# A change to a kernel

A Trainium2 kernel in raw Bass. Each change is traced through the code before it is run; then its result is given, and at the end why.

## The inputs

From the reference program:

~~~python
kernel_name = 'mk_xattn_ffn_d1_seqx_r2_40f416'
~~~

The reference program's inputs, by name, type and shape:

~~~text
x: float32 [4, 1024, 1024]
ctx_2048: float32 [4, 1024, 1024]
L0_xattn_gamma: float32 []
L0_ffn_U: float32 [8, 1024, 64]
L0_ffn_V: float32 [8, 64, 1024]
L0_ffn_W1: float32 [1024, 1024]
L0_ffn_b1: float32 [1024]
L0_ffn_W2: float32 [1024, 8]
L0_ffn_b2: float32 [8]
~~~

## The kernel

This version passes the check below. Parts that the changes do not touch are left out, as marked.

~~~python
from contextlib import ExitStack
import concourse.bass as bass
from concourse import mybir
F32 = mybir.dt.float32
F32R = mybir.dt.float32r
ALU = mybir.AluOpType
ACT = mybir.ActivationFunctionType
AX_X = mybir.AxisListType.X
P = 128
BANK = 512
FIRST = 4
EPS = 1e-5
class SbufMap:
    def __init__(self, nc, offset):
        self.nc, self.at = nc, offset
    def tensor(self, name, shape, dtype=F32):
        size = 4
        for n in shape[1:]:
            size *= n
        got = self.nc.alloc_sbuf_tensor_at(name, shape, dtype, offset=self.at)
        self.at += (size + 31) // 32 * 32
        assert self.at <= self.nc.sbuf_usable_end, name
        return got
def as_f32(tile):
    return tile.bitcast(F32)
def interleave(big, small, lead, rate):
# ... lines 27 to 29 left out
    while big or small:
        order += small[:rate]
        del small[:rate]
# ... lines 33 to 59 stand in the diff
    for b in range(4):
        under = SbufMap(nc, place.at)
# ... lines 62 to 64 left out
    q_hi, q_lo, k_hi, k_lo = ([place.tensor(f"{name}0", [P, L], F32R)] for name in ("q_hi", "q_lo", "k_hi", "k_lo"))
    for name, tiles in (("q_hi", q_hi), ("q_lo", q_lo), ("k_hi", k_hi), ("k_lo", k_lo)):
# ... lines 67 to 70 left out
    q32 = place.tensor("q32", [P, L])
    v_raw = place.tensor("v_raw", [P, JB, P])
    assert place.at == shared["nt_at"] + 8 * L * 4
# ... lines 74 to 83 stand in the diff
    first_rstd = [place.tensor(f"first_rstd{k}", [P, 1]) for k in range(FIRST)]
    first_neg_mean = [place.tensor(f"first_neg_mean{k}", [P, 1]) for k in range(FIRST)]
    first_shift = [place.tensor(f"first_shift{k}", [P, 1]) for k in range(FIRST)]
    gamma_col = place.tensor("gamma_col", [P, 1])
    stats = [place.tensor(f"stats{b}", [P, 12]) for b in range(2)]
    mean_var = [place.tensor(f"mean_var{b}", [P, 2]) for b in range(2)]
# ... lines 90 to 99 left out
    scores, attended = shared["scores"], shared["attended"]
# ... lines 101 to 107 stand in the diff
    s_negmean = sem("s_negmean")
    s_q32, s_qhi, s_qlo = sem("s_q32"), sem("s_qhi"), sem("s_qlo")
# ... lines 110 to 112 left out
    s_pthi, s_ptlo = sem("s_pthi"), sem("s_ptlo")
# ... lines 114 to 122 stand in the diff
    s_f_n = [sem(f"s_f_n{k}") for k in range(FIRST)]
    s_turn, s_hi, s_lo = shared["s_turn"], shared["s_hi"], shared["s_lo"]
    first_n = shared["first_n"]
# ... lines 126 to 128 left out
    def quarter_in(h, n, j, parity, lag):
        back = (j - lag) // JB
        at = (j - lag) % JB
        if isinstance(h, int) and h + back < 0 or isinstance(h, int) and h + back >= heads:
            return None
# ... lines 134 to 142 stand in the diff
        slot(heads - 1, (heads - 1) * JB, 1, False, True)
        return heads, heads * JB
    def sync(sp):
        def rows_of(h):
            return bass.ts(h, P)
        def load_x(h):
            sp.dma_start(x_raw[:], x[rows_of(h), :]).then_inc(s_x_in, 16)
        def load_k(h):
            sp.dma_start(k_raw[:], ctx[rows_of(h), :]).then_inc(s_k_in, 16)
# ... lines 152 to 154 left out
        def load_v_native(h, parity):
# ... lines 156 to 163 stand in the diff
            for pair in range(2):
# ... lines 165 to 168 left out
        def send_gain(h, half):
            sp.wait_ge(s_gain, h * 2 + half + 1)
            sp.dma_start(scratch[bass.ds(h * 2 + half, 1), :].rearrange("a (p j) -> (a p) j", p=P),
# ... lines 172 to 186 stand in the diff
            known = isinstance(h, int)
            if not first:
                gather(h - 1, n - JB, 1, 1 - parity)
# ... lines 190 to 205 stand in the diff
        load_v(0)
        for tile, dram in shared["loads"]:
            sp.dma_start(tile, dram).then_inc(s_pre, 16)
# ... lines 209 to 212 left out
        load_v_native(0, 0)
# ... lines 214 to 239 stand in the diff
            nc.gpsimd.tensor_tensor(q_scale[b][:], var_scaled[b][:], minus_half[:], ALU.pow).then_inc(s_qscale, 1)
            pool.wait_ge(s_negmean, h + 1)
            pool.wait_ge(s_qscale, h + 1)
            nc.gpsimd.tensor_tensor(q_shift[b][:], neg_mean[b][:], q_scale[b][:], ALU.mult).then_inc(s_qshift, 1)
        def low_keys(h, b):
            pool.wait_ge(s_khi, h + 1)
            nc.gpsimd.tensor_tensor(k_lo[b][:], k_raw[:], as_f32(k_hi[b][:]), ALU.subtract).then_inc(s_klo, 1)
# ... lines 247 to 255 stand in the diff
            count, half, q, _, parity = quarter
            keys = slice(*QUARTER_KEYS[q])
            pool.wait_ge(s_pthi, count + 1)
            nc.gpsimd.tensor_tensor(pt_lo[2 * parity + half][:, :, keys, :], pt[2 * parity + half][:, :, keys, :],
# ... lines 260 to 270 stand in the diff
            pool.wait_ge(s_f_rstd, k + 1)
# ... lines 272 to 290 stand in the diff
                    first_factor(0)
        nc.gpsimd.memset(minus_half[:], -0.5).then_inc(s_const, 1)
        nc.gpsimd.memset(shared["zero_col"][:], 0.0).then_inc(s_const, 1)
        nc.gpsimd.memset(ident[:], 0.0).then_inc(s_const, 1)
        pool.wait_ge(s_const, 3)
        nc.gpsimd.affine_select(out=ident[:], in_=ident[:], compare_op=ALU.not_equal, fill=1.0, base=0,
                                pattern=[[-1, P]], channel_multiplier=1).then_inc(s_const, 1)
# ... lines 298 to 300 left out
        for j in range(JB):
# ... lines 302 to 319 stand in the diff
        def high_probs(quarter):
            if quarter is None:
                return
            count, half, q, head, parity = quarter
            if q == 0:
                act.wait_ge(s_gather[half], head * GATHERS + GATHERS)
            if not (isinstance(head, int) and head < 1):
                act.wait_ge(s_pv, count - (JB - 1))
            nc.scalar.activation(hi[half][q][:], pt[2 * parity + half][:, :, slice(*QUARTER_KEYS[q]), :],
                                 ACT.Copy).then_inc(s_pthi, 1)
        def load_x(h):
            act.dma_start(x_raw[:], x[rows_of(h), :]).then_inc(s_x_in, 16)
        def load_k(h):
            act.dma_start(k_raw[:], ctx[rows_of(h), :]).then_inc(s_k_in, 16)
        def load_v(h):
            act.dma_start(v_raw[:, 0:SPLIT, :], ctx_t[rows_of(h), 0:SPLIT * P].rearrange("p (b d) -> p b d", d=P)
                         ).then_inc(s_v_in, 16)
# ... lines 337 to 345 stand in the diff
                act.wait_ge(s_blocks, s - 1)
            nc.scalar.activation(probs[j % 2][:], scores[j % 2][:], ACT.Exp, bias=neg_max[:, j:j + 1],
                                 accum_out=row_sum[b][:, j:j + 1]).then_inc(s_exp, 1)
        def queries(h, b):
            act.wait_ge(s_qshift, h + 1)
            if not (isinstance(h, int) and h == 0):
                act.wait_ge(s_qlo, h)
# ... lines 353 to 383 left out
        def slot(h, n, parity, first, last):
            known = isinstance(h, int)
            more = not (known and h + 2 >= heads)
            for j in range(JB):
# ... lines 388 to 403 left out
                if j == 5 and more:
                    act.wait_ge(s_q32, h + 2)
                    load_x(h + 2)
                if j == 5 and not first:
# ... lines 408 to 421 stand in the diff
                if last and j == 7:
# ... lines 423 to 427 left out
        def first_high(u):
            act.wait_ge(s_turn, u + 1)
            nc.scalar.activation(shared["nt_hi"][first_place(u)], first_turned[u % 2], ACT.Copy).then_inc(s_hi, 1)
        for j in range(4):
            high_probs(quarter_in(h, n, j, 0, HIGH_LAG))
            if j == 1:
                normalise_first(1)
# ... lines 435 to 446 stand in the diff
            if not (isinstance(s, int) and s < 2):
                pe.wait_ge(s_exp, s - 1)
            queries = slice(j * P, (j + 1) * P)
            for i, (q, k) in enumerate(((q_hi, k_hi), (q_hi, k_lo), (q_lo, k_hi))):
                if j == 0 and i == 0:
                    pe.wait_ge(s_qhi, h + 1)
# ... lines 453 to 457 left out
                for c in range(2):
                    last = mm(scores[j % 2][:, c * BANK:(c + 1) * BANK], q[b][:, queries],
                              k[b][:, c * BANK:(c + 1) * BANK], start=(i == 0), stop=(i == 2))
            last.then_inc(s_scores, 1)
        def attended_products(quarter):
# ... lines 463 to 465 left out
            at = 2 * b + half
            pe.wait_ge(s_ptlo, count + 1)
            if q == 0:
                if half == 0:
# ... lines 470 to 476 stand in the diff
                    v = v_lo if i == 2 else v_hi
                    moved = pt_lo[at][:, :, key, :] if i == 1 else hi[half][q][:, :, key - first_key, :]
# ... lines 479 to 482 left out
            ins.then_inc(s_pv, 1)
# ... lines 484 to 496 left out
        pe.wait_ge(s_const, 4)
        h, n = over_heads(pe, slot)
        for j in range(JB):
            attended_products(quarter_in(h, n, j, 0, LAG))
# ... lines 501 to 515 stand in the diff
            nc.vector.tensor_reduce(neg_max[:, j:j + 1], scores[j % 2][:], AX_X, ALU.max,
# ... lines 517 to 523 left out
        def statistics(h, b, c):
            if c == 0:
                dve.wait_ge(s_x_in, h * 16 + 16)
            nc.vector.bn_stats(stats[b][:, 6 * c:6 * c + 6],
                               x_raw[:, c * BANK:(c + 1) * BANK]).then_inc(s_stat, 1)
        def variance(h, b):
            nc.vector.bn_aggr(mean_var[b][:], stats[b][:]).then_inc(s_stats, 1)
            dve.wait_ge(s_stats, h + 1)
            nc.vector.tensor_scalar(neg_mean[b][:], mean_var[b][:, 0:1], -1.0, None, ALU.mult).then_inc(s_negmean, 1)
            nc.vector.tensor_scalar(var_scaled[b][:], mean_var[b][:, 1:2], EPS, float(P),
                                    ALU.add, ALU.mult).then_inc(s_var, 1)
        def inverse_sums(h, half, b):
# ... lines 536 to 541 stand in the diff
                nc.vector.bn_stats(stats[k % 2][:, 6 * c:6 * c + 6],
                                   first_n[k][:, c * BANK:(c + 1) * BANK]).then_inc(s_f_stat, 1)
            dve.wait_ge(s_f_stat, 2 * k + 2)
            nc.vector.bn_aggr(first_mean_var[k][:], stats[k % 2][:]).then_inc(s_f_stats, 1)
            dve.wait_ge(s_f_stats, k + 1)
            nc.vector.tensor_scalar(first_neg_mean[k][:], first_mean_var[k][:, 0:1], -1.0, None,
                                    ALU.mult).then_inc(s_f_var, 1)
            nc.vector.tensor_scalar(first_var_eps[k][:], first_mean_var[k][:, 1:2], EPS, None,
                                    ALU.add).then_inc(s_f_var, 1)
        def low_first(u):
            dve.wait_ge(s_hi, u + 1)
            at = first_place(u)
# ... lines 554 to 560 stand in the diff
                    dve.wait_ge(s_stat, h * 2 + 4)
                if j == 0 and not first:
# ... lines 563 to 570 stand in the diff
                    inverse_sums(h, 0, parity)
                if j in (0, 1) and not last:
# ... lines 573 to 603 stand in the diff
    groups = tiles // GT
    KB = D // P
    E = shared["w2_raw"].shape[2]
# ... lines 607 to 612 left out
    w2_both = shared["w2_both"]
    w2_raw, b1_col, b2_row = shared["w2_raw"], shared["b1_col"], shared["b2_row"]
    place = SbufMap(nc, shared["end"])
    home = shared["first_n"]
# ... lines 617 to 622 left out
    low, after = SbufMap(nc, place.at), SbufMap(nc, place.at)
    hidden = [place.tensor(f"hidden{b}", [P, BANK]) for b in range(2)]
# ... lines 625 to 637 stand in the diff
    logit_part = place.tensor("logit_part", [P, GT, E])
    logits = place.tensor("logits", [P, GT, E])
# ... lines 640 to 645 left out
    assert place.at <= shared["top_at"]
    work, lt_ps, l_ps, y_ps = (shared[name] for name in ("work", "lt_ps", "l_ps", "y_ps"))
# ... lines 648 to 654 stand in the diff
    s_squares, s_nhi, s_nlo = sem("s_squares"), sem("s_nhi"), sem("s_nlo")
# ... lines 656 to 665 left out
    s_y, s_yadd = [sem(f"s_y{b}") for b in range(2)], sem("s_yadd")
# ... lines 667 to 674 left out
    def gathered(k):
# ... lines 676 to 684 stand in the diff
    v_ready = len(chunks)
    chunks += [(u_raw[:, k, :], u_hi[:, k, :], u_lo[:, k, :]) for k in range(RB)]
    def chunks_at(e):
        return range(2 * e + 1, min(2 * e + 3, len(chunks)))
    def weights_loaded(eng, n):
        if n == 0:
            eng.wait_ge(shared["s_w1_low"], 16 * len(shared["w1_low_loads"]))
        if n in shared["w1_high_firsts"]:
            eng.wait_ge(shared["s_w1_high"][shared["w1_high_firsts"].index(n)], 16)
        if n == KB:
            eng.wait_ge(shared["s_v_all"], 16 * len(shared["v_loads"]))
        if n == v_ready:
# ... lines 697 to 703 stand in the diff
                sp.wait_ge(s_out[b], g * 32 + (i // 4) * 16)
            sp.dma_start(result[b][:], x1[bass.ts(g * GT + i // 2, P), i % 2 * BANK:(i % 2 + 1) * BANK]
                         ).then_inc(s_res[b], 16)
# ... lines 707 to 718 left out
        def spread_alpha(g, r):
# ... lines 720 to 723 left out
            for e in range(2):
                sp.dma_start(alpha_wide[r % 2][64 * e:64 * e + 64, :],
                             alphas[bass.ds(g * E + (2 * r + e), 1), :].rearrange("a n -> (a n)")
# ... lines 727 to 746 stand in the diff
            for r in range(RB):
                spread_alpha(g, r)
            store(g, 0)
            for i in range(1, 5):
                if not last and i < 3:
                    gather(g, i + 1)
                store(g, i)
# ... lines 754 to 760 stand in the diff
            sp.wait_ge(s_out[b], groups * 32)
    def gpsimd(pool):
# ... lines 763 to 788 stand in the diff
                                 bias=b1_col[:, e:e + 1]).then_inc(s_relu, 1)
            act.wait_ge(s_relu, g * KB + (e + 1))
            nc.scalar.activation(ht_hi[e % 2][:], hidden[e % 2][:], ACT.Copy).then_inc(s_hhi, 1)
        def high_gated(g, r):
            act.wait_ge(s_gated, g * RB + (r + 1))
            nc.scalar.activation(gt_hi[:, r, :], gated[:, r, :], ACT.Copy).then_inc(s_ghi, 1)
        def high_n(g, k):
            if k == 0:
                act.wait_ge(s_v, g * RB + RB)
            act.wait_ge(s_n_in[k], g * GATHERS + GATHERS)
            nc.scalar.activation(tokens_of(nt_hi, k), gathered(k), ACT.Copy).then_inc(s_nhi, 1)
        def slot(g, first, last):
# ... lines 801 to 807 stand in the diff
            act.wait_ge(s_centred, g + 1)
            nc.scalar.activation(e_logits[:], centred[:], ACT.Exp).then_inc(s_exp, 1)
            act.wait_ge(s_at_turn, g + 1)
            nc.scalar.activation(alpha_t[:], lt_ps[0:GT * E, 0:P], ACT.Copy).then_inc(s_at, 1)
            for r in range(RB):
                high_gated(g, r)
# ... lines 814 to 823 stand in the diff
        def hidden_products(g, e):
            def product(k, i):
                if k == 0 and i == 0:
                    if e == 0 and isinstance(g, int) and g == 0:
                        pe.wait_ge(s_lo, LEAD)
# ... lines 829 to 919 left out
    def low_weights(n, dve):
        raw, hi, lo = chunks[n]
        dve.wait_ge(s_whi, n + 1)
        nc.vector.tensor_tensor(lo, raw, as_f32(hi), ALU.subtract).then_inc(s_wlo, 1)
    def vector_first(dve):
        dve.wait_ge(s_w2, 1)
        nc.vector.tensor_tensor(w2_both[:, :, E:2 * E], w2_raw[:], as_f32(w2_both[:, :, 0:E]),
                                ALU.subtract).then_inc(s_w2, 1)
# ... lines 928 to 943 stand in the diff
        def turn_squares(g, k, first):
# ... lines 945 to 949 left out
            nc.vector.transpose(away[k][:].rearrange("p (m c) -> p m c", c=32), home[k][:]).then_inc(s_squares, 1)
# ... lines 951 to 980 left out
        def add_residual(g, i):
            dve.wait_ge(s_y[i % 2], g * GT + (i // 2 + 1))
            dve.wait_ge(s_res[i % 4], g * 32 + (i // 4 * 16 + 16))
            nc.vector.tensor_tensor(result[i % 4][:], y_ps[i % 2], result[i % 4][:],
                                    ALU.add).then_inc(s_yadd, 1)
        def slot(g, first, last):
            for e in range(KB):
# ... lines 988 to 990 left out
                if e in STATISTICS_AT and not last:
                    k = STATISTICS_AT.index(e)
                    statistics(g, k)
                    dve.wait_ge(s_stat, g * (2 * GT) + (2 * k + 2))
                if e in NORMALISED_AT and not last:
                    normalise(g, NORMALISED_AT.index(e))
                if e in SQUARES_AT and not last:
                    turn_squares(g, SQUARES_AT.index(e), first)
                low_hidden(g, e)
# ... lines 1000 to 1005 stand in the diff
            low_gated(g, 1)
# ... lines 1007 to 1009 left out
            for i in range(2 * GT):
                add_residual(g, i)
# ... lines 1012 to 1022 stand in the diff
    place = SbufMap(nc, (nc.sbuf_base + 31) // 32 * 32)
    shared = {
        "w2_raw": place.tensor("w2_raw", [P, KB, E]),
        "w2_both": place.tensor("w2_both", [P, KB, 2 * E], F32R),
        "b1_col": place.tensor("b1_col", [P, KB]),
        "b2_row": place.tensor("b2_row", [P, E]),
        "ident": place.tensor("ident", [P, P]),
# ... lines 1030 to 1045 left out
    shared["first_n"] = [place.tensor(f"first_n{k}", [P, D]) for k in range(FIRST)]
# ... lines 1047 to 1063 left out
    with ExitStack() as stack:
        def sem(name):
# ... lines 1066 to 1074 stand in the diff
        attended = shared["attended"] = [psum(f"attended{b}", [P, BANK]) for b in range(2)]
        halves = [slice(c * BANK, (c + 1) * BANK) for c in range(2)]
        shared["turned"] = [tile[:] for tile in spare]
        shared["spare"] = [tile[:].rearrange("p k n -> p (k n)") for tile in spare]
        shared["work"] = [scores[1][:, half] for half in halves]
# ... lines 1080 to 1110 stand in the diff
    from concourse.bass_utils import run_bass_kernel_spmd
    x = np.asarray(inputs["x"])
    ctx = np.asarray(inputs["ctx_2048"])
    B, S, D = x.shape
    heads = B * S // P
    U, V = np.asarray(inputs["L0_ffn_U"]), np.asarray(inputs["L0_ffn_V"])
    experts, _, rank = U.shape
    ctx_t = ctx.reshape(heads, P, 2, 2, D // P, P // 4).transpose(0, 5, 3, 2, 4, 1)
# ... lines 1119 to 1134 left out
    args = [nc.dram_tensor(name, a.shape, mybir.dt.from_np(a.dtype), kind="ExternalInput").ap()
            for name, a in arrays.items()]
    args.append(nc.dram_tensor("out", (B * S, D), F32, kind="ExternalOutput").ap())
# ... lines 1138 to 1140 left out
~~~

## The check

Each version is built for the chip and then run in the instruction-level simulator with its race detector on. The run must end, and the outputs must be finite and agree with the reference within bounds. A version can fail by a data race, a semaphore race, a deadlock, NaN or inf, wrong values, a read of memory that it has not written, or a refusal by the build. The simulator fills memory that was never written with NaN and refuses most reads of bytes that still belong to an earlier tile.

## Change 1, to the kernel above

~~~diff
--- before.py
+++ after.py
@@ -33,27 +33,26 @@
         order += big[:1]
         del big[:1]
     return order
-def attention(nc, sem, x, ctx, ctx_t, gamma, x1, scratch, shared):
+def attention(nc, sem, x, ctx, ctx_t, gamma, att, x1, scratch, shared):
     rows, L = x.shape
     heads = rows // P
     JB = L // P
     HALF = JB // 2
-    SPLIT = 5
+    SPLIT = 6
     NAT = JB - SPLIT
     QB = 4
     SB = P // QB
     LAG = 12
     LOW_LAG = 10
     HIGH_LAG = 9
-    QUARTER_KEYS = ((0, 1), (1, 2), (2, 3), (3, 5))
+    QUARTER_KEYS = ((0, 1), (1, 2), (2, 4), (4, 6))
     assert L == 2 * BANK and HALF * P == BANK
     place = SbufMap(nc, shared["loaded_at"])
     pb = [place.tensor(f"pb{b}", [P, QB * JB, HALF, SB]) for b in range(2)]
     hi = [[place.tensor(f"pt_hi{b}_{q}", [P, QB, hi_k - lo_k, P], F32R) for q, (lo_k, hi_k) in
            enumerate(QUARTER_KEYS)] for b in range(1)]
     top = SbufMap(nc, shared["top_at"])
-    x1_out = [top.tensor(f"x1_out{b}", [P, BANK]) for b in range(2)]
-    hi.append([(top if q < 2 else place).tensor(f"pt_hi1_{q}", [P, QB, hi_k - lo_k, P], F32R)
+    hi.append([(top if q < 3 else place).tensor(f"pt_hi1_{q}", [P, QB, hi_k - lo_k, P], F32R)
                for q, (lo_k, hi_k) in enumerate(QUARTER_KEYS)])
     assert place.at == shared["loaded_end"]
     pt, pt_lo = [], []
@@ -74,10 +73,10 @@
     v_hi = [place.tensor(f"v_hi{b}", [P, SPLIT, P], F32R) for b in range(2)]
     v_lo = [place.tensor(f"v_lo{b}", [P, SPLIT, P], F32R) for b in range(2)]
     v_nat = [place.tensor(f"v_nat{b}", [P, NAT, P]) for b in range(2)]
-    x_res = place.tensor("x_res", [P, L])
+    x_half = place.tensor("x_half", [P, BANK])
     probs = [place.tensor(f"probs{b}", [P, L]) for b in range(2)]
-    gain_row = [place.tensor(f"gain_row{b}", [P, BANK]) for b in range(2)]
-    scaled = [place.tensor(f"scaled{b}", [P, BANK]) for b in range(2)]
+    gain_row = place.tensor("gain_row", [P, BANK])
+    att_out = [place.tensor(f"att_out{b}", [P, BANK]) for b in range(2)]
     first_in_order = [place.tensor("first_in_order0", [P, L])] + shared["first_n"][:FIRST - 1]
     first_mean_var = [place.tensor(f"first_mean_var{k}", [P, 2]) for k in range(FIRST)]
     first_var_eps = [place.tensor(f"first_var_eps{k}", [P, 1]) for k in range(FIRST)]
@@ -101,7 +100,7 @@
     first_turned = shared["turned"]
     s_gamma = sem("s_gamma")
     s_x_in, s_k_in, s_v_in, s_vn_in = sem("s_x_in"), sem("s_k_in"), sem("s_v_in"), sem("s_vn_in")
-    s_res_in = [sem(f"s_res_in{b}") for b in range(2)]
+    s_res_in = sem("s_res_in")
     s_pre = shared["s_pre"]
     s_stat, s_stats, s_var, s_qscale, s_qshift = (sem("s_stat"), sem("s_stats"), sem("s_var"), sem("s_qscale"),
                                                   sem("s_qshift"))
@@ -114,9 +113,9 @@
     s_pv = shared["s_pv"]
     s_inv, s_gain = sem("s_inv"), sem("s_gain")
     s_gain_out = [sem(f"s_gain_out{b}") for b in range(2)]
-    s_gain_in = [sem(f"s_gain_in{b}") for b in range(2)]
-    s_scaled, s_added = sem("s_scaled"), shared["s_added"]
-    s_x1, s_const = shared["s_x1"], shared["s_const"]
+    s_gain_in, s_scaled, s_added = sem("s_gain_in"), sem("s_scaled"), sem("s_added")
+    s_att_out = shared["s_att_out"]
+    s_att, s_const = shared["s_att"], shared["s_const"]
     s_f_in = [sem(f"s_f_in{k}") for k in range(FIRST)]
     s_f_stat, s_f_stats, s_f_var, s_f_rstd = sem("s_f_stat"), sem("s_f_stats"), sem("s_f_var"), sem("s_f_rstd")
     s_f_shift = sem("s_f_shift")
@@ -134,9 +133,9 @@
         return n + (j - lag), at // 4, at % 4, h + back, (parity + back) % 2
     def over_heads(eng, slot):
         slot(0, 0, 0, True, False)
-        for h in range(1, 4):
+        for h in range(1, FIRST + 4):
             slot(h, h * JB, h % 2, False, False)
-        with eng.Fori(2, heads // 2 - 1) as pair:
+        with eng.Fori(FIRST // 2 + 2, heads // 2 - 1) as pair:
             slot(pair * 2, pair * (2 * JB), 0, False, False)
             slot(pair * 2 + 1, pair * (2 * JB) + JB, 1, False, False)
         slot(heads - 2, (heads - 2) * JB, 0, False, False)
@@ -156,8 +155,8 @@
             sp.dma_start(v_nat[parity][:], ctx_t[rows_of(h), SPLIT * P:].rearrange("p (b d) -> p b d", d=P)
                          ).then_inc(s_vn_in, 16)
         def load_residual(h, b):
-            half = slice(b * BANK, (b + 1) * BANK)
-            sp.dma_start(x_res[:, half], x[rows_of(h), half]).then_inc(s_res_in[b], 16)
+            sp.wait_ge(s_added, h * 2 + b)
+            sp.dma_start(x_half[:], x[rows_of(h), b * BANK:(b + 1) * BANK]).then_inc(s_res_in, 16)
         def gather(h, n, half, parity):
             sp.wait_ge(s_blocks, n + 4 * half + 4)
             dst = pt[2 * parity + half]
@@ -172,15 +171,21 @@
                           gain[half][:]).then_inc(s_gain_out[half], 16)
         def spread_gain(h, half):
             sp.wait_ge(s_gain_out[half], h * 16 + 16)
-            sp.dma_start(gain_row[half][:], scratch[bass.ds(h * 2 + half, 1), :].rearrange("a n -> (a n)")
-                          .partition_broadcast(P)).then_inc(s_gain_in[half], 16)
-        def store_x1(h, b):
-            sp.wait_ge(s_added, h * 2 + b + 1)
-            sp.dma_start(x1[rows_of(h), b * BANK:(b + 1) * BANK], x1_out[b][:]).then_inc(s_x1[b], 16)
+            sp.wait_ge(s_scaled, h * 2 + half)
+            sp.dma_start(gain_row[:], scratch[bass.ds(h * 2 + half, 1), :].rearrange("a n -> (a n)")
+                         .partition_broadcast(P)).then_inc(s_gain_in, 16)
+        def store_attended(h, b):
+            if isinstance(h, int) and h < FIRST:
+                sp.wait_ge(s_added, h * 2 + b + 1)
+                dst = x1
+            else:
+                sp.wait_ge(s_att_out, h * 2 + b + 1)
+                dst = att
+            sp.dma_start(dst[rows_of(h), b * BANK:(b + 1) * BANK], att_out[b][:]).then_inc(s_att[b], 16)
         def load_first(n):
             sp.wait_ge(s_scores, n)
             for b in range(2):
-                sp.wait_ge(s_x1[b], 16 * len(first_n))
+                sp.wait_ge(s_att[b], 16 * len(first_n))
             for k, tile in enumerate(first_n):
                 sp.dma_start(tile[:], x1[bass.ts(k, P), :]).then_inc(s_f_in[k], 16)
         def slot(h, n, parity, first, last):
@@ -190,16 +195,19 @@
             if last:
                 load_first(n)
             if not (known and h < 3):
-                store_x1(h - 3, 1)
+                store_attended(h - 3, 1)
+            if known and 2 <= h < FIRST + 2:
+                spread_gain(h - 2, 1)
+                load_residual(h - 2, 1)
             if not first:
                 send_gain(h - 1, 1)
-                spread_gain(h - 1, 0)
             gather(h, n, 0, parity)
             if not (known and h < 2):
-                store_x1(h - 2, 0)
+                store_attended(h - 2, 0)
             send_gain(h, 0)
-            if not first:
-                spread_gain(h - 1, 1)
+            if known and 1 <= h < FIRST + 1:
+                spread_gain(h - 1, 0)
+                load_residual(h - 1, 0)
         load_x(0)
         load_k(0)
         sp.dma_start(gamma_col[:], gamma.rearrange("a b -> (a b)").partition_broadcast(P)).then_inc(s_gamma, 16)
@@ -214,26 +222,20 @@
         h, n = over_heads(sp, slot)
         gather(h - 1, n - JB, 1, 1)
         send_gain(h - 1, 1)
-        spread_gain(h - 1, 0)
-        store_x1(h - 3, 1)
-        load_residual(h - 2, 1)
+        store_attended(h - 3, 1)
         sp.wait_ge(s_gather[0], heads * GATHERS)
         for tile, dram in shared["w1_low_loads"]:
             sp.dma_start(tile, dram).then_inc(shared["s_w1_low"], 16)
-        store_x1(h - 2, 0)
-        load_residual(h - 1, 0)
-        sp.wait_ge(s_scaled, h * 2 - 2)
-        spread_gain(h - 1, 1)
+        store_attended(h - 2, 0)
         sp.wait_ge(s_gather[1], heads * GATHERS)
         for k, (tile, dram) in enumerate(shared["w1_high_loads"]):
             sp.dma_start(tile, dram).then_inc(shared["s_w1_high"][k], 16)
-        store_x1(h - 2, 1)
-        load_residual(h - 1, 1)
-        store_x1(h - 1, 0)
+        store_attended(h - 2, 1)
+        store_attended(h - 1, 0)
         sp.wait_ge(s_pv, n)
         for tile, dram in shared["v_loads"]:
             sp.dma_start(tile, dram).then_inc(shared["s_v_all"], 16)
-        store_x1(h - 1, 1)
+        store_attended(h - 1, 1)
     def gpsimd(pool):
         def scale_of_queries(h, b):
             pool.wait_ge(s_var, h + 1)
@@ -247,9 +249,6 @@
         def low_values(h, b):
             pool.wait_ge(s_vhi, h + 1)
             nc.gpsimd.tensor_tensor(v_lo[b][:], v_raw[:, 0:SPLIT, :], as_f32(v_hi[b][:]), ALU.subtract).then_inc(s_vlo, 1)
-        def low_queries(h, b):
-            pool.wait_ge(s_qhi, h + 1)
-            nc.gpsimd.tensor_tensor(q_lo[b][:], q32[:], as_f32(q_hi[b][:]), ALU.subtract).then_inc(s_qlo, 1)
         def low_probs(quarter):
             if quarter is None:
                 return
@@ -260,11 +259,8 @@
                                     as_f32(hi[half][q][:]), ALU.subtract).then_inc(s_ptlo, 1)
         def add_residual(h, b):
             pool.wait_ge(s_scaled, h * 2 + b + 1)
-            pool.wait_ge(s_res_in[b], h * 16 + 16)
-            if not (isinstance(h, int) and h == 0):
-                pool.wait_ge(s_x1[b], h * 16)
-            nc.gpsimd.tensor_tensor(x1_out[b][:], x_res[:, b * BANK:(b + 1) * BANK], scaled[b][:],
-                                    ALU.add).then_inc(s_added, 1)
+            pool.wait_ge(s_res_in, (h * 2 + b) * 16 + 16)
+            nc.gpsimd.tensor_tensor(att_out[b][:], att_out[b][:], x_half[:], ALU.add).then_inc(s_added, 1)
         def first_factor(k):
             pool.wait_ge(s_f_var, 2 * k + 2)
             nc.gpsimd.tensor_tensor(first_rstd[k][:], first_var_eps[k][:], minus_half[:], ALU.pow).then_inc(s_f_rstd, 1)
@@ -272,19 +268,15 @@
             nc.gpsimd.tensor_tensor(first_shift[k][:], first_neg_mean[k][:], first_rstd[k][:],
                                     ALU.mult).then_inc(s_f_shift, 1)
         def slot(h, n, parity, first, last):
-            early = isinstance(h, int) and h < 2
+            own = isinstance(h, int) and 2 <= h < FIRST + 2
             for j in range(JB):
-                if j == 6 and not last:
-                    low_queries(h + 1, 1 - parity)
                 low_probs(quarter_in(h, n, j, parity, LOW_LAG))
-                if j == 0 and not (isinstance(h, int) and h < 3):
-                    add_residual(h - 3, 1)
                 if j == 2 and not last:
                     low_keys(h + 1, 1 - parity)
                 if j == 3 and not last:
                     scale_of_queries(h + 1, 1 - parity)
-                if j == 4 and not early:
-                    add_residual(h - 2, 0)
+                if j in (3, 7) and own:
+                    add_residual(h - 2, j // 4)
                 if j == 7:
                     low_values(h, parity)
                 if last and j == 6:
@@ -302,18 +294,17 @@
             if j == 0:
                 first_factor(1)
             low_probs(quarter_in(h, n, j, 0, LOW_LAG))
-            if j == 0:
-                add_residual(h - 3, 1)
-            if j == 1:
-                add_residual(h - 2, 0)
             if j in (1, 2):
                 first_factor(j + 1)
-            if j == 5:
-                add_residual(h - 2, 1)
         for j in range(2):
             low_probs(quarter_in(h + 1, n + JB, j, 1, LOW_LAG))
-        add_residual(h - 1, 0)
-        add_residual(h - 1, 1)
+    def take_attended(h, n, half, act):
+        act.wait_ge(s_pv, n + 4 * half + 4)
+        if not (isinstance(h, int) and h == 0):
+            act.wait_ge(s_att[half], h * 16)
+        nc.scalar.activation(att_out[half][:].rearrange("p (j a c) -> p a j c", j=HALF, c=SB),
+                             attended[half][:].rearrange("p (a j c) -> p a j c", j=HALF, c=SB),
+                             ACT.Copy).then_inc(s_att_out, 1)
     def scalar(act):
         def rows_of(h):
             return bass.ts(h, P)
@@ -337,9 +328,6 @@
         def load_v_native(h, parity):
             act.dma_start(v_nat[parity][:], ctx_t[rows_of(h), SPLIT * P:].rearrange("p (b d) -> p b d", d=P)
                          ).then_inc(s_vn_in, 16)
-        def load_residual(h, b):
-            half = slice(b * BANK, (b + 1) * BANK)
-            act.dma_start(x_res[:, half], x[rows_of(h), half]).then_inc(s_res_in[b], 16)
         def exps(s, j, b):
             act.wait_ge(s_max, s + 1)
             if not (isinstance(s, int) and s < 2):
@@ -408,14 +396,8 @@
                     if not (known and h < 2):
                         act.wait_ge(s_pv, n - JB)
                     load_v_native(h, parity)
-                if j == 6 and not first:
-                    if not (known and h < 2):
-                        act.wait_ge(s_added, h * 2 - 3)
-                    load_residual(h - 1, 0)
-                if j == 2 and not (known and h < 2):
-                    if not (known and h < 3):
-                        act.wait_ge(s_added, h * 2 - 4)
-                    load_residual(h - 2, 1)
+                if j in (1, 5) and not (known and h < 2):
+                    take_attended(h - 2, n - 2 * JB, j // 4, act)
                 if j == 4 and not last:
                     queries(h + 1, 1 - parity)
                     high_queries(h + 1, n + JB, 1 - parity)
@@ -435,12 +417,18 @@
             first_high(j)
             if j == 0:
                 gains(h - 1, 1)
+                take_attended(h - 2, n - 2 * JB, 0, act)
         normalise_first(2)
         normalise_first(3)
         for j in range(4, JB):
             high_probs(quarter_in(h, n, j, 0, HIGH_LAG))
             first_high(j)
+            if j == 5:
+                take_attended(h - 2, n - 2 * JB, 1, act)
         high_probs(quarter_in(h + 1, n + JB, 0, 1, HIGH_LAG))
+        take_attended(h - 1, n - JB, 0, act)
+    def scalar_end(act):
+        take_attended(heads - 1, (heads - 1) * JB, 1, act)
     def tensor(pe):
         mm = nc.tensor.matmul
         def score_products(s, j, h, b):
@@ -470,7 +458,7 @@
                     pe.wait_ge(s_vlo, h + 1)
                     pe.wait_ge(s_vn_in, h * 16 + 16)
                 if not (isinstance(h, int) and h == 0):
-                    pe.wait_ge(s_scaled, h * 2 + half - 1)
+                    pe.wait_ge(s_att_out, h * 2 + half - 1)
             first_key, end_key = QUARTER_KEYS[q]
             for key in range(first_key, end_key):
                 for i in range(3):
@@ -501,15 +489,6 @@
             turn_first(j)
         for j in range(4):
             attended_products(quarter_in(h + 1, n + JB, j, 1, LAG))
-    def scale_attended(h, n, half, dve):
-        dve.wait_ge(s_pv, n + 4 * half + 4)
-        dve.wait_ge(s_gain_in[half], h * 16 + 16)
-        if not (isinstance(h, int) and h == 0):
-            dve.wait_ge(s_added, h * 2 + half - 1)
-        nc.vector.tensor_tensor(scaled[half][:].rearrange("p (j a c) -> p a j c", j=HALF, c=SB),
-                                attended[half][:].rearrange("p (a j c) -> p a j c", j=HALF, c=SB),
-                                gain_row[half][:].rearrange("p (a c j) -> p a j c", j=HALF, c=SB),
-                                ALU.mult).then_inc(s_scaled, 1)
     def vector(dve):
         def maxima(s, j):
             dve.wait_ge(s_scores, s + 1)
@@ -536,6 +515,15 @@
             if not (isinstance(h, int) and h == 0):
                 dve.wait_ge(s_gain, h * 2 + half - 1)
             nc.vector.reciprocal(inv_sum[half][:], row_sum[b][:, half * HALF:(half + 1) * HALF]).then_inc(s_inv, 1)
+        def scale_attended(h, half):
+            dve.wait_ge(s_att_out, h * 2 + half + 1)
+            dve.wait_ge(s_gain_in, (h * 2 + half) * 16 + 16)
+            own = att_out[half][:].rearrange("p (j a c) -> p a j c", j=HALF, c=SB)
+            nc.vector.tensor_tensor(own, own, gain_row[:].rearrange("p (a c j) -> p a j c", j=HALF, c=SB),
+                                    ALU.mult).then_inc(s_scaled, 1)
+        def low_queries(h, b):
+            dve.wait_ge(s_qhi, h + 1)
+            nc.vector.tensor_tensor(q_lo[b][:], q32[:], as_f32(q_hi[b][:]), ALU.subtract).then_inc(s_qlo, 1)
         def first_statistics(k):
             dve.wait_ge(s_f_in[k], 16)
             for c in range(2):
@@ -554,7 +542,7 @@
             nc.vector.tensor_tensor(shared["nt_lo"][at], first_turned[u % 2], as_f32(shared["nt_hi"][at]),
                                     ALU.subtract).then_inc(s_lo, 1)
         def slot(h, n, parity, first, last):
-            early = isinstance(h, int) and h < 2
+            own = isinstance(h, int) and 2 <= h < FIRST + 2
             for j in range(JB):
                 maxima(n + j, j)
                 if j == 3 and not last:
@@ -563,8 +551,8 @@
                     blocks(n - 1, JB - 1, h - 1)
                 elif j > 0:
                     blocks(n + j - 1, j - 1, h)
-                if j in (2, 6) and not early:
-                    scale_attended(h - 2, n - 2 * JB, j // 4, dve)
+                if j in (3, 7) and own:
+                    scale_attended(h - 2, j // 4)
                 if j == 2 and not first:
                     inverse_sums(h - 1, 1, 1 - parity)
                 if j == 6:
@@ -573,31 +561,25 @@
                     statistics(h + 1, 1 - parity, j)
                 if j == 3 and not last:
                     variance(h + 1, 1 - parity)
+                if j == 6 and not last:
+                    low_queries(h + 1, 1 - parity)
                 if last and j in (5, 7):
                     first_statistics(j // 2 - 2)
         statistics(0, 0, 0)
         statistics(0, 0, 1)
         dve.wait_ge(s_stat, 2)
         variance(0, 0)
-        dve.wait_ge(s_qhi, 1)
-        nc.vector.tensor_tensor(q_lo[0][:], q32[:], as_f32(q_hi[0][:]), ALU.subtract).then_inc(s_qlo, 1)
+        low_queries(0, 0)
         h, n = over_heads(dve, slot)
         blocks(n - 1, JB - 1, h - 1)
-        scale_attended(h - 2, n - 2 * JB, 0, dve)
         inverse_sums(h - 1, 1, 1)
         first_statistics(2)
         first_statistics(3)
         dve.wait_ge(s_vlo, h)
-        for u in range(4):
+        for u in range(2 * FIRST):
             low_first(u)
-        scale_attended(h - 2, n - 2 * JB, 1, dve)
-        for u in range(4, 2 * FIRST):
-            low_first(u)
-        scale_attended(h - 1, n - JB, 0, dve)
-    def vector_end(dve):
-        scale_attended(heads - 1, (heads - 1) * JB, 1, dve)
-    return sync, gpsimd, scalar, tensor, vector, vector_end
-def mixture(nc, sem, x1, alphas, shared, out):
+    return sync, gpsimd, scalar, tensor, vector, scalar_end
+def mixture(nc, sem, x, att, x1, scratch, alphas, shared, out):
     rows, D = x1.shape
     tiles = rows // P
     GT = BANK // P
@@ -625,13 +607,17 @@
     ht_lo = [low.tensor(f"ht_lo{b}", [P, BANK], F32R) for b in range(2)]
     logits_t = after.tensor("logits_t", [2 * E, BANK])
     assert place.at == under.at
+    lent = SbufMap(nc, place.at)
     gt_hi = place.tensor("gt_hi", [P, RB, BANK], F32R)
+    gain_wide = lent.tensor("gain_wide", [P, D])
+    x_wide = [lent.tensor(f"x_wide{b}", [P, D]) for b in range(2)]
     alpha_wide = [place.tensor(f"alpha_wide{b}", [P, BANK]) for b in range(2)]
+    assert place.at == lent.at
     alpha_t = place.tensor("alpha_t", [GT * E, P])
     top = SbufMap(nc, shared["top_at"])
     result = [top.tensor(f"result{b}", [P, BANK]) for b in range(4)]
     ident, minus_half = shared["ident"], shared["minus_half"]
-    stats = place.tensor("stats2", [P, 12])
+    stats = [place.tensor(f"stats2{b}", [P, 12]) for b in range(2)]
     mean_var = [place.tensor(f"mean_var2{k}", [P, 2]) for k in range(GT)]
     var_eps = [place.tensor(f"var_eps{k}", [P, 1]) for k in range(GT)]
     rstd = [place.tensor(f"rstd{k}", [P, 1]) for k in range(GT)]
@@ -648,7 +634,8 @@
     value_ps = shared["spare"] + work
     s_u_in = sem("s_u_in")
     s_w2, s_whi, s_wlo = sem("s_w2"), sem("s_whi"), sem("s_wlo")
-    s_xin = [sem(f"s_xin{b}") for b in range(2)]
+    s_xin, s_gain_wide, s_mult, s_sum, s_x1 = sem("s_xin2"), sem("s_gain_wide"), sem("s_mult"), sem("s_sum"), sem("s_x1")
+    s_x_wide = [sem(f"s_x_wide{b}") for b in range(2)]
     s_stat, s_stats, s_var, s_rstd, s_normed = (sem("s_stat2"), sem("s_stats2"), sem("s_var2"),
                                                 sem("s_rstd"), sem("s_normed"))
     s_turn, s_lo = shared["s_turn"], shared["s_lo"]
@@ -676,9 +663,9 @@
         return home[k][:].rearrange("p (a k c) -> p a k c", a=4, c=32)
     def tokens_of(nt, k):
         return nt[:, :, k * P:(k + 1) * P].rearrange("p k (a c) -> p a k c", c=32)
-    STATISTICS_AT = (1, 2, 5, 6)
-    NORMALISED_AT = (2, 3, 6, 7)
-    SQUARES_AT = (3, 4)
+    STATISTICS_AT = (2, 3)
+    NORMALISED_AT = (3, 4)
+    SQUARES_AT = (4, 5)
     cols = [slice(e * P, (e + 1) * P) for e in range(KB)]
     chunks = [(w1_raw[:, :, c], w1_hi[:, :, c], w1_lo[:, :, c]) for c in cols]
     chunks += [(v_raw[:, k:k + 2, :], v_hi[:, k:k + 2, :], v_lo[:, k:k + 2, :]) for k in range(0, KB, 2)]
@@ -697,7 +684,19 @@
             eng.wait_ge(s_u_in, 16)
     def sync(sp):
         def load(t, k):
-            sp.dma_start(home[k][:], x1[bass.ts(t, P), :]).then_inc(s_xin[k % 2], 16)
+            sp.dma_start(home[k][:], att[bass.ts(t, P), :]).then_inc(s_xin, 16)
+        def load_gain(t, g, k):
+            if not (isinstance(g, int) and g == 0 and k == 0):
+                sp.wait_ge(s_mult, g * GT + k)
+            sp.dma_start(gain_wide[:], scratch[bass.ts(t, 2), :].rearrange("a n -> (a n)")
+                         .partition_broadcast(P)).then_inc(s_gain_wide, 16)
+        def load_x(t, g, k):
+            if k >= 2:
+                sp.wait_ge(s_sum, g * GT + (k - 1))
+            sp.dma_start(x_wide[k % 2][:], x[bass.ts(t, P), :]).then_inc(s_x_wide[k % 2], 16)
+        def store_x1(t, g, k):
+            sp.wait_ge(s_sum, g * GT + (k + 1))
+            sp.dma_start(x1[bass.ts(t, P), :], home[k][:]).then_inc(s_x1, 16)
         def load_residual(g, i):
             b = i % 4
             if not (isinstance(g, int) and g == 0 and i < 4):
@@ -727,20 +726,34 @@
                              .partition_broadcast(64)).then_inc(s_wide[r % 2], 16)
         def slot(g, first, last):
             if not last:
+                t = g * GT + GT
+                if not first:
+                    sp.wait_ge(s_y[1], g * GT)
+                load_gain(t, g, 0)
+                for k in range(2):
+                    load_x(t + k, g, k)
                 for k in range(2):
                     if first:
                         sp.wait_ge(s_turn, LEAD)
                     else:
                         sp.wait_ge(s_n_in[k + 2], g * GATHERS)
-                    load(g * GT + (GT + k), k)
+                    load(t + k, k)
                 if first:
-                    sp.wait_ge(shared["s_pv"], tiles * KB)
                     sp.dma_start(u_raw[:], shared["u_dram"]).then_inc(s_u_in, 16)
+                load_gain(t + 1, g, 1)
+                store_x1(t, g, 0)
+                load_x(t + 2, g, 2)
+                load_gain(t + 2, g, 2)
+                store_x1(t + 1, g, 1)
+                load_x(t + 3, g, 3)
                 gather(g, 0)
                 gather(g, 1)
                 for k in range(2, GT):
                     sp.wait_ge(s_n_in[k - 2], g * GATHERS + GATHERS)
-                    load(g * GT + (GT + k), k)
+                    load(t + k, k)
+                load_gain(t + 3, g, 3)
+                store_x1(t + 2, g, 2)
+                store_x1(t + 3, g, 3)
             for i in range(4):
                 load_residual(g, i)
             store_alpha(g)
@@ -754,7 +767,7 @@
                 load_residual(g, i + 3)
             for i in range(5, 2 * GT):
                 store(g, i)
-        for s in shared["s_x1"]:
+        for s in shared["s_att"]:
             sp.wait_ge(s, 16 * tiles)
         over_groups(sp, slot)
         for b in range(4):
@@ -763,26 +776,43 @@
         def factor(g, k):
             pool.wait_ge(s_var, g * GT + (k + 1))
             nc.gpsimd.tensor_tensor(rstd[k][:], var_eps[k][:], minus_half[:], ALU.pow).then_inc(s_rstd, 1)
+        def scale_and_add(g, k):
+            pool.wait_ge(s_xin, (g * GT + k) * 16 + 16)
+            pool.wait_ge(s_gain_wide, (g * GT + k) * 16 + 16)
+            halves = home[k][:].rearrange("p (h j q) -> p h j q", h=2, q=P)
+            nc.gpsimd.tensor_tensor(halves, halves, gain_wide[:].rearrange("p (h q j) -> p h j q", h=2, q=P),
+                                    ALU.mult).then_inc(s_mult, 1)
+            pool.wait_ge(s_x_wide[k % 2], g * 32 + (k // 2 * 16 + 16))
+            pool.wait_ge(s_mult, g * GT + (k + 1))
+            nc.gpsimd.tensor_tensor(home[k][:], home[k][:], x_wide[k % 2][:], ALU.add).then_inc(s_sum, 1)
         def low_n(g, k):
             pool.wait_ge(s_nhi, g * GT + (k + 1))
             nc.gpsimd.tensor_tensor(tokens_of(nt_lo, k), gathered(k), as_f32(tokens_of(nt_hi, k)),
                                     ALU.subtract).then_inc(s_nlo, 1)
         def slot(g, first, last):
             if not last:
-                for k in range(GT):
-                    factor(g, k)
+                for pair in range(2):
+                    for k in range(2 * pair, 2 * pair + 2):
+                        scale_and_add(g, k)
+                    for k in range(2 * pair, 2 * pair + 2):
+                        factor(g, k)
                 for k in range(GT):
                     low_n(g, k)
         over_groups(pool, slot)
+    def high_weights(n, act):
+        raw, hi, lo = chunks[n]
+        weights_loaded(act, n)
+        nc.scalar.activation(hi, raw, ACT.Copy).then_inc(s_whi, 1)
+    def scalar_first(act):
+        act.wait_ge(shared["s_pre"], 16 * len(shared["loads"]))
+        nc.scalar.activation(w2_both[:, :, 0:E], w2_raw[:], ACT.Copy).then_inc(s_w2, 1)
+        act.wait_ge(shared["s_pv"], KB * (tiles - 1))
+        high_weights(0, act)
     def scalar(act):
-        def split_weights(n):
-            raw, hi, lo = chunks[n]
-            weights_loaded(act, n)
-            nc.scalar.activation(hi, raw, ACT.Copy).then_inc(s_whi, 1)
         def high_hidden(g, e):
             act.wait_ge(s_hidden, g * KB + (e + 1))
             if isinstance(g, int) and g == 0 and e == 0:
-                act.wait_ge(shared["s_added"], 2 * tiles)
+                act.wait_ge(shared["s_att_out"], 2 * tiles)
             if not (isinstance(g, int) and g == 0 and e < 2):
                 act.wait_ge(s_route, g * KB + (e - 1))
             nc.scalar.activation(hidden[e % 2][:], work[e % 2], ACT.Relu,
@@ -801,7 +831,7 @@
             for e in range(KB):
                 if first:
                     for n in chunks_at(e):
-                        split_weights(n)
+                        high_weights(n, act)
                 high_hidden(g, e)
             act.wait_ge(s_route, g * KB + KB)
             nc.scalar.activation(logits_t[:], lt_ps[0:2 * E, :], ACT.Copy).then_inc(s_lt_out, 1)
@@ -814,10 +844,6 @@
             if not last:
                 for k in range(GT):
                     high_n(g, k)
-        act.wait_ge(shared["s_pre"], 16 * len(shared["loads"]))
-        nc.scalar.activation(w2_both[:, :, 0:E], w2_raw[:], ACT.Copy).then_inc(s_w2, 1)
-        act.wait_ge(shared["s_pv"], KB * (tiles - 1))
-        split_weights(0)
         over_groups(act, slot)
     def tensor(pe):
         mm = nc.tensor.matmul
@@ -928,16 +954,18 @@
         low_weights(0, dve)
     def vector(dve):
         def statistics(g, k):
-            b = k % 2
-            dve.wait_ge(s_xin[b], g * 32 + (k // 2 * 16 + 16))
+            dve.wait_ge(s_sum, g * GT + (k + 1))
             for c in range(2):
-                nc.vector.bn_stats(stats[:, 6 * c:6 * c + 6],
+                nc.vector.bn_stats(stats[k % 2][:, 6 * c:6 * c + 6],
                                    home[k][:, c * BANK:(c + 1) * BANK]).then_inc(s_stat, 1)
-        def variance(g, k):
-            nc.vector.bn_aggr(mean_var[k][:], stats[:]).then_inc(s_stats, 1)
+        def variance(g, k, others=None):
+            nc.vector.bn_aggr(mean_var[k][:], stats[k % 2][:]).then_inc(s_stats, 1)
             dve.wait_ge(s_stats, g * GT + (k + 1))
+            if others is not None:
+                dve.wait_ge(s_stat, others)
             nc.vector.tensor_scalar(var_eps[k][:], mean_var[k][:, 1:2], EPS, None, ALU.add).then_inc(s_var, 1)
         def normalise(g, k):
+            dve.wait_ge(s_x1, (g * GT + k) * 16 + 16)
             dve.wait_ge(s_rstd, g * GT + (k + 1))
             nc.vector.tensor_scalar(home[k][:], home[k][:], mean_var[k][:, 0:1], rstd[k][:],
                                     ALU.subtract, ALU.mult).then_inc(s_normed, 1)
@@ -1000,6 +1028,14 @@
                 if e in STATISTICS_AT and not last:
                     variance(g, k)
             softmax(g)
+            if not last:
+                statistics(g, 2)
+                dve.wait_ge(s_stat, g * (2 * GT) + 6)
+                statistics(g, 3)
+                variance(g, 2, g * (2 * GT) + 8)
+                variance(g, 3)
+                normalise(g, 2)
+                normalise(g, 3)
             gate(g, 0)
             gate(g, 1)
             low_gated(g, 0)
@@ -1012,11 +1048,12 @@
                 if i < 2 and not last:
                     turn_squares(g, i + 2, first)
         over_groups(dve, slot)
-    return sync, gpsimd, scalar, tensor, vector, vector_first
+    return sync, gpsimd, scalar, tensor, vector, scalar_first, vector_first
 def cross_attention_and_mixture(nc, x, ctx, ctx_t, gamma, u_t, v_t, w1, b1_t, w2, b2, out):
     D, KR = v_t.shape
     E = w2.shape[1]
     KB, RB = D // P, KR // P
+    att = nc.dram_tensor("attended_rows", tuple(x.shape), F32, kind="Internal").ap()
     x1 = nc.dram_tensor("x1", tuple(x.shape), F32, kind="Internal").ap()
     alphas = nc.dram_tensor("alphas", (x.shape[0] // BANK * E, BANK), F32, kind="Internal").ap()
     scratch = nc.dram_tensor("gains", (2 * x.shape[0] // P, BANK), F32, kind="Internal").ap()
@@ -1066,9 +1103,9 @@
             return stack.enter_context(nc.semaphore(name))
         def psum(name, shape):
             return stack.enter_context(nc.psum_tensor(name, shape, F32))
-        for name in ("s_pre", "s_const", "s_pv", "s_added", "s_turn", "s_hi", "s_lo", "s_w1_low", "s_v_all"):
+        for name in ("s_pre", "s_const", "s_pv", "s_att_out", "s_turn", "s_hi", "s_lo", "s_w1_low", "s_v_all"):
             shared[name] = sem(name)
-        shared["s_x1"] = [sem(f"s_x1{b}") for b in range(2)]
+        shared["s_att"] = [sem(f"s_att{b}") for b in range(2)]
         shared["s_w1_high"] = [sem(f"s_w1_high{k}") for k in range(len(shared["w1_high_loads"]))]
         scores = shared["scores"] = [psum(f"scores{b}", [P, 2 * BANK]) for b in range(2)]
         spare = [psum(f"spare{b}", [P, 4, P]) for b in range(2)]
@@ -1080,31 +1117,32 @@
         shared["lt_ps"] = scores[0][:, halves[0]]
         shared["l_ps"] = scores[0][:, halves[1]].rearrange("p (i n) -> p i n", n=P)
         shared["y_ps"] = [tile[:] for tile in attended]
-        parts = (attention(nc, sem, x, ctx, ctx_t, gamma, x1, scratch, shared), mixture(nc, sem, x1, alphas, shared, out))
+        *attention_parts, scalar_end = attention(nc, sem, x, ctx, ctx_t, gamma, att, x1, scratch, shared)
+        *mixture_parts, scalar_first, vector_first = mixture(nc, sem, x, att, x1, scratch, alphas, shared, out)
         block = stack.enter_context(nc.Block())
         @block.sync
         def _(sp):
-            for sync, *_ in parts:
-                sync(sp)
+            attention_parts[0](sp)
+            mixture_parts[0](sp)
         @block.gpsimd
         def _(pool):
-            for _, gpsimd, *_ in parts:
-                gpsimd(pool)
+            attention_parts[1](pool)
+            mixture_parts[1](pool)
         @block.scalar
         def _(act):
-            for _, _, scalar, *_ in parts:
-                scalar(act)
+            attention_parts[2](act)
+            scalar_first(act)
+            scalar_end(act)
+            mixture_parts[2](act)
         @block.tensor
         def _(pe):
-            for *_, tensor, _, _ in parts:
-                tensor(pe)
+            attention_parts[3](pe)
+            mixture_parts[3](pe)
         @block.vector
         def _(dve):
-            (*_, attention_vector, attention_end), (*_, mixture_vector, mixture_first) = parts
-            attention_vector(dve)
-            mixture_first(dve)
-            attention_end(dve)
-            mixture_vector(dve)
+            attention_parts[4](dve)
+            vector_first(dve)
+            mixture_parts[4](dve)
 def kernel(**inputs):
     import numpy as np
     import concourse.bacc as bacc
~~~

### Trace

1. The diff in order, no judgement.
- SPLIT goes 5 to 6 and QUARTER_KEYS become 1, 1, 2, 2 keys. `x1_out` leaves `top`, and three `pt_hi1` quarters go there.
- `x_res` becomes `x_half`, `gain_row` becomes one tile, and `scaled` becomes `att_out`.
- `s_res_in` and `s_gain_in` become single semaphores. `s_x1` becomes `s_att`, and `s_att_out` is new.
- `over_heads` peels heads 0 to 7.
- SP: new waits in `load_residual` and `spread_gain`. `store_attended` writes `x1` for h < 4, else `att`. Gains are spread only for the first four heads.
- Pool loses `low_queries` (moved to DVE) and adds residuals in place. ACT gains `take_attended`, which drains PSUM `attended`. PE waits on `s_att_out`.
- Mixture: `gain_wide` and `x_wide` are lent over `gt_hi` and `alpha_wide`. `s_xin` becomes one semaphore. `load_gain`, `load_x`, `store_x1` and `scale_and_add` are new. Statistics 2 and 3 move after softmax, and `stats` doubles.
- Driver: `att` DRAM tensor, parts reordered, `scalar_first` before `scalar_end`.

2. Space for the high probabilities. One key is QB*P*4 = 2048 B. Before, `place` held 5 + 3 = 8 keys; now it holds 6 + 2 = 8, so `assert place.at == shared["loaded_end"]` still holds. `top` held 4096 B of `x1_out` plus 2 keys = 8192 B, and now 4 keys = 8192 B, which equals the four `result` tiles. `v_hi` and `v_lo` add 2048 B, `v_nat` drops 1024, `x_half` 2048 and `gain_row` 2048. The `pt_lo` shapes are left out.

3. Are single `s_gain_in` and `s_res_in` safe? `spread_gain(h, half)` waits `s_scaled >= h*2+half`. The scale that makes that count itself waited `(h*2+half-1)*16+16` on `s_gain_in`. So one spread is in flight at a time. `load_residual` waits `s_added >= h*2+b`, and that add waited on `s_res_in`. One is in flight there too.

4. Does the attention pipeline stall? Take slot 2.
- SP stores nothing for h-3, spreads (0,1) after `s_scaled >= 1` and then gathers.
- The scale for (0,0) is at DVE j = 3; it needs `take_attended(0,0)` at ACT j = 1 and the spread issued at the end of SP slot 1.
- SP slot 1 ends with `spread_gain(0,0)` and `load_residual(0,0)`, whose counts are 0.
- In slot 2, SP then waits for `s_added >= 1` (Pool j = 3), and at the end spreads (1,0) after `s_scaled >= 2`, given at DVE j = 7. That scale needs `spread_gain(0,1)`, already issued, and the take at ACT j = 5.
- `load_residual(1,0)` waits `s_added >= 2`, Pool j = 7.

No engine needs the next SP gather before that point. Slot 5 is the last own slot: it spreads (3,1), and DVE scales heads h-2 = 0 to 3. A middle slot such as 8 stores from `s_att_out` alone.

5. PSUM reuse. PE waits `s_att_out >= h*2+half-1` before rewriting `attended[half]`. For h = 1, half 0 that is 1, the take of (0,0); for half 1 it is 2. ACT takes are in order 0,0; 0,1; 1,0. The ACT writes go to SBUF fp32, which is legal. `att_out` reuse waits `s_att[half] >= h*16`, and each store of that half follows the preceding take, so only one is in flight per semaphore.

6. Lent buffers in the mixture. `gt_hi` takes RB*2048 B and `alpha_wide` 4096 B; the three lent tiles take 12288 B. They match when RB = 4, which the assert checks. In slot g > 0 SP waits `s_y[1] >= g*GT` before `load_gain`, so the former group's products are finished. `high_gated` follows `gate`, which on DVE follows `statistics(g, 3)` and so `s_sum` of k = 3. That closes both directions.

7. Are the mixture's DMA counts unambiguous? `s_x_wide` is split by k % 2, and `load_x` for k >= 2 waits `s_sum >= g*GT + (k-1)`, so the preceding load of that semaphore was consumed. `load_gain` waits `s_mult >= g*GT + k`, so one is in flight.

8. The same question for `s_xin`. The removed line gave `.then_inc(s_xin[k % 2], 16)`; the new one gives `.then_inc(s_xin, 16)`. In slot 0 SP runs
`for k in range(2): if first: sp.wait_ge(s_turn, LEAD) ... load(t + k, k)`.
Both passes wait for the same `s_turn` value, so the loads of rows 4 and 5 into `home[0]` and `home[1]` are issued back to back. No wait on `s_xin`, `s_mult` or `s_sum` stands between them. Pool waits `s_xin >= (0*4+0)*16+16 = 16` for k = 0.

The value 16 can be made of part of each load. The Trainium skill's DMA page says each of up to 16 engines posts its own +1, and that two DMAs in flight sharing a semaphore let a wait pass before the first has landed; it asks for one semaphore per in-flight slot. So `scale_and_add(0, 0)` may multiply `home[0]` before its data is complete.

Could a later trip be better? For g = 1 the waits are `s_n_in[2]` and `s_n_in[3]` at `GATHERS`, both old gathers, again with nothing from `s_xin`. For k = 2 and 3 the waits are on `s_n_in[0]` and `s_n_in[1]`, gathers that do not depend on load 2. Every group therefore has two increments that can meet one wait. Every such wait for an even k is ambiguous. This is met in the first mixture slot.

9. Is `scratch` ordered before `load_gain`? The removed `spread_gain(h-1, ...)` calls waited `s_gain_out`. Now the last sends, for head heads-1, have no later wait on `s_gain_out` in the printed SP code, and the mixture waits only `s_att`. The DMA page says two DMAs on one queue are not ordered. Rows of the last tile are read at t = tiles-1 with nothing printed that orders them after the sends, unless the waits on `s_att` do. Earlier tiles depend on `gains`, which is left out. This is a DRAM race, but it concerns the last group load, later than step 8.

10. `x1` read by `load_residual(g, i)`: DVE `normalise` waits `s_x1`, and the chain through turns and gathers brings that to SP. `store_x1` increments one `s_x1` for k = 2 and 3. Store 2 waits `s_sum` 3, store 3 waits `s_sum` 4, and nothing waits for store 2 to complete. `normalise(g, 2)` at `(g*GT+2)*16+16` can be met by store 3's increments. Stores 0 and 1 are likewise unseparated by an `s_x1` wait. This is the same kind of fault as step 8.

11. `high_hidden` now waits `s_att_out` where `s_added` stood, while the final `att_out` store may still read. Whether `hidden` overlies `att_out` depends on left-out offsets.

12. Weighing. The build sums and the attention pipeline close. The first fault met is the shared `s_xin` with two loads outstanding, on every schedule, followed by `s_x1` of the same kind; the unwaited gain sends may come later as a data race. The forecast is a semaphore race report, with a data race as the nearest alternative.

Verdict before the run: it fails with a semaphore race (chance of passing: 9 in 100).

### Result

The version failed with a semaphore race.

~~~text
SemaphoreRace: Pool (I-1485) waits for semaphore $165 s_xin2 >= 16, which can be met by SP (I-681) (incremented it to 16) and also by SP (I-683) (incremented it to 32): on hardware the wait may pass after either.
~~~

## Trying a fix

Step 8 found it: `SP (I-681)` and `SP (I-683)` are the slot-0 loads of `home[0]` and `home[1]`, and `Pool (I-1485)` is the `>= 16` wait on `$165 s_xin2`. Step 10's `s_x1`, step 9's unwaited gain sends and step 11's possible overlap are covered by the patch too.

~~~diff
--- before.py
+++ after.py
@@ -237,4 +237,6 @@
             sp.dma_start(tile, dram).then_inc(shared["s_v_all"], 16)
         store_attended(h - 1, 1)
+        for b in range(2):
+            sp.wait_ge(s_gain_out[b], heads * 16)
     def gpsimd(pool):
         def scale_of_queries(h, b):
@@ -635,5 +637,7 @@
     s_u_in = sem("s_u_in")
     s_w2, s_whi, s_wlo = sem("s_w2"), sem("s_whi"), sem("s_wlo")
-    s_xin, s_gain_wide, s_mult, s_sum, s_x1 = sem("s_xin2"), sem("s_gain_wide"), sem("s_mult"), sem("s_sum"), sem("s_x1")
+    s_gain_wide, s_mult, s_sum = sem("s_gain_wide"), sem("s_mult"), sem("s_sum")
+    s_xin = [sem(f"s_xin2_{b}") for b in range(2)]
+    s_x1 = [sem(f"s_x1_{b}") for b in range(2)]
     s_x_wide = [sem(f"s_x_wide{b}") for b in range(2)]
     s_stat, s_stats, s_var, s_rstd, s_normed = (sem("s_stat2"), sem("s_stats2"), sem("s_var2"),
@@ -685,5 +689,5 @@
     def sync(sp):
         def load(t, k):
-            sp.dma_start(home[k][:], att[bass.ts(t, P), :]).then_inc(s_xin, 16)
+            sp.dma_start(home[k][:], att[bass.ts(t, P), :]).then_inc(s_xin[k % 2], 16)
         def load_gain(t, g, k):
             if not (isinstance(g, int) and g == 0 and k == 0):
@@ -697,5 +701,5 @@
         def store_x1(t, g, k):
             sp.wait_ge(s_sum, g * GT + (k + 1))
-            sp.dma_start(x1[bass.ts(t, P), :], home[k][:]).then_inc(s_x1, 16)
+            sp.dma_start(x1[bass.ts(t, P), :], home[k][:]).then_inc(s_x1[k % 2], 16)
         def load_residual(g, i):
             b = i % 4
@@ -778,5 +782,5 @@
             nc.gpsimd.tensor_tensor(rstd[k][:], var_eps[k][:], minus_half[:], ALU.pow).then_inc(s_rstd, 1)
         def scale_and_add(g, k):
-            pool.wait_ge(s_xin, (g * GT + k) * 16 + 16)
+            pool.wait_ge(s_xin[k % 2], g * 32 + (k // 2 * 16 + 16))
             pool.wait_ge(s_gain_wide, (g * GT + k) * 16 + 16)
             halves = home[k][:].rearrange("p (h j q) -> p h j q", h=2, q=P)
@@ -813,5 +817,6 @@
             act.wait_ge(s_hidden, g * KB + (e + 1))
             if isinstance(g, int) and g == 0 and e == 0:
-                act.wait_ge(shared["s_att_out"], 2 * tiles)
+                for s in shared["s_att"]:
+                    act.wait_ge(s, 16 * tiles)
             if not (isinstance(g, int) and g == 0 and e < 2):
                 act.wait_ge(s_route, g * KB + (e - 1))
@@ -966,5 +971,5 @@
             nc.vector.tensor_scalar(var_eps[k][:], mean_var[k][:, 1:2], EPS, None, ALU.add).then_inc(s_var, 1)
         def normalise(g, k):
-            dve.wait_ge(s_x1, (g * GT + k) * 16 + 16)
+            dve.wait_ge(s_x1[k % 2], g * 32 + (k // 2 * 16 + 16))
             dve.wait_ge(s_rstd, g * GT + (k + 1))
             nc.vector.tensor_scalar(home[k][:], home[k][:], mean_var[k][:, 0:1], rstd[k][:],
~~~

Rows k and k + 2 now share a semaphore. Load and store k + 2 follow `gather(g, k)`, hence `normalise(g, k)` and its waits; the next group's follow `s_n_in[2]` and `s_n_in[3]`. Each wait then counts one outstanding transfer. The added waits hang on SP work that needs nothing from the mixture, so no cycle appears. Two more semaphores are used. Overlaps through left-out offsets, such as the lent tiles, remain the main risk. Chance of passing: 66 in 100.

The patched version passed the check.

The run bears out that splitting `s_xin` by `k % 2` cures the reported fault; the patched version was not run on a chip. No hunk was run alone, so the pass does not show that the others were needed. Two of them may order more than needed: the `s_gain_out` waits, and the `s_att` waits that hold `hidden` back until the last stores. "unwaited gain sends" holds only of printed lines, since `gains` is left out. The overlap and the gather chain rest on left-out lines too. "needs nothing from the mixture" is too strong: the last `store_attended` waits for the take in `scalar_end`, and ACT runs the mixture's `scalar_first` before it. The passing run shows no deadlock.

## Why change 1 failed

The rule is the Trainium skill's DMA page: engines finish independently and each posts its own +1, so a count below the total of the transfers in flight on one semaphore does not show which of them has landed. Such transfers need separate semaphores unless the wait counts them all, as the wait on `s_w1_low` does. Before the change `s_xin[k % 2]` gave the two loads separate ones. In the patched version load 2 comes after `store_x1(t + 1, g, 1)`, whose wait on `s_sum` shows load 0 consumed. A chip could be harmed: `home[0]` might be multiplied before all of it has landed (not run).

The trace in hindsight. The forecast of the trace was right, and step 8 decided it.

Step 10 named the same fault on `s_x1`. The message does not report it, and the patched version splits that semaphore too. Its "nothing waits for store 2 to complete" is too strong: nothing does before store 3 is issued, but `normalise(g, 3)` waits for a count that needs both stores.

Step 9 overclaims with "This is a DRAM race". It had found only "nothing printed that orders them", with the waits on `s_att` left open, and `gains` is left out. The patched version adds waits for those sends, so its pass does not show whether they were needed.

Step 11 was rightly left as a doubt on hidden offsets; the patched version waits there as well, which settles nothing about the overlap.

To carry over. Where several DMAs share a semaphore, check for each wait that every increment it does not count is ordered after the wait or after the increments that it counts; otherwise two in flight can together meet the lower count.
